# A change to a kernel

A Trainium2 kernel in Tile for eight cores. Each change is traced through the code before it is run; then its result is given, and at the end why.

## The inputs

From the reference program:

~~~python
kernel_name = 'mk_seq_preln_d1_jaxref_r4_d73c2d'
_drawn_inputs = setup_float32
def setup_float32(seed: int=0):
    np.random.seed(seed)
    _w = jnp.asarray
    def _L0_attn_setup():
        import jax, jax.numpy as jnp
        import numpy as np
        D_MODEL = 256
        NUM_HEADS = 16
        B, S = (1, 1024)
        key = jax.random.key(0)
        kx, kq, kk, kv, ko = jax.random.split(key, 5)
        std = (1.0 / D_MODEL) ** 0.5
        def trunc(k):
            return std * jax.random.truncated_normal(k, -3.0, 3.0, (D_MODEL, D_MODEL), dtype=jnp.float32)
        return {'x': jax.random.normal(kx, (B, S, D_MODEL), dtype=jnp.float32), 'W_Q': trunc(kq), 'W_K': trunc(kk), 'W_V': trunc(kv), 'W_O': trunc(ko)}
    _L0_attn_in = _L0_attn_setup()
    def _L0_ffn_setup():
        import jax, jax.numpy as jnp
        import numpy as np
        HIDDEN = 256
        MOE_FF = 128
        SHARED_FF = 704
        NUM_EXPERTS = 16
        TOP_K = 2
        NORM_TOPK = True
        key = jax.random.key(0)
        ks = jax.random.split(key, 8)
        s = 0.02
        return {'layer_input': jax.random.normal(ks[0], (1, 512, HIDDEN), dtype=jnp.float32), 'gate_w': jax.random.normal(ks[1], (NUM_EXPERTS, HIDDEN), dtype=jnp.float32) * s, 'w_gate_up': jax.random.normal(ks[2], (NUM_EXPERTS, HIDDEN, 2 * MOE_FF), dtype=jnp.float32) * s, 'w_down': jax.random.normal(ks[3], (NUM_EXPERTS, MOE_FF, HIDDEN), dtype=jnp.float32) * s, 'shared_w_gate': jax.random.normal(ks[4], (SHARED_FF, HIDDEN), dtype=jnp.float32) * s, 'shared_w_up': jax.random.normal(ks[5], (SHARED_FF, HIDDEN), dtype=jnp.float32) * s, 'shared_w_down': jax.random.normal(ks[6], (HIDDEN, SHARED_FF), dtype=jnp.float32) * s, 'shared_gate_w': jax.random.normal(ks[7], (1, HIDDEN), dtype=jnp.float32) * s}
    _L0_ffn_in = _L0_ffn_setup()
    _d = {'L0_attn_x': _L0_attn_in['x'], 'L0_attn_W_Q': _L0_attn_in['W_Q'], 'L0_attn_W_K': _L0_attn_in['W_K'], 'L0_attn_W_V': _L0_attn_in['W_V'], 'L0_attn_W_O': _L0_attn_in['W_O'], 'L0_ffn_gate_w': _L0_ffn_in['gate_w'], 'L0_ffn_w_gate_up': _L0_ffn_in['w_gate_up'], 'L0_ffn_w_down': _L0_ffn_in['w_down'], 'L0_ffn_shared_w_gate': _L0_ffn_in['shared_w_gate'], 'L0_ffn_shared_w_up': _L0_ffn_in['shared_w_up'], 'L0_ffn_shared_w_down': _L0_ffn_in['shared_w_down'], 'L0_ffn_shared_gate_w': _L0_ffn_in['shared_gate_w']}
    _x0 = _d['L0_attn_x']
    _d['L0_attn_x'] = jax.random.normal(jax.random.fold_in(jax.random.key(0), 1), (8, 512, 256), dtype=_x0.dtype)
    del _x0
    return _d
def setup_float32(seed=0):
    import zlib
    import numpy as np
    out = dict(_drawn_inputs(seed))
    spreads = {}
    factors = {'L0_ffn_gate_w': 7.261,
     'L0_ffn_w_gate_up': 6.734,
     'L0_ffn_w_down': 6.73,
     'L0_ffn_shared_w_gate': 4.117,
     'L0_ffn_shared_w_up': 4.06,
     'L0_ffn_shared_w_down': 4.078,
     'L0_ffn_shared_gate_w': 8.0}
    for name, (base, spread) in spreads.items():
        noise = np.random.default_rng([zlib.crc32(name.encode()), seed]).standard_normal(out[name].shape)
        drawn = base * np.exp(spread * noise) if base else spread * noise
        out[name] = jnp.asarray(drawn.astype(out[name].dtype))
    for name, factor in factors.items():
        out[name] = (out[name] * factor).astype(out[name].dtype)
    return out
def setup_inputs():
    return {k: jnp.asarray(v).astype(jnp.bfloat16) for k, v in setup_float32(0).items()}
~~~

## The kernel

This version passes the check below.

~~~python
from contextlib import ExitStack
import concourse.bass as bass
import concourse.tile as tile
from concourse import mybir
from concourse.masks import make_identity
BF = mybir.dt.bfloat16
HF = mybir.dt.float16
F32 = mybir.dt.float32
ALU = mybir.AluOpType
ACT = mybir.ActivationFunctionType
P = 128
S = 512
D = 256
NT = 4
H = 16
E = 16
FF = 704
FB = 6
EPS = 1e-5
DEN_MIN = 1e-20
DEN_MAX = 1e30
BIG = 3.0e38
SILU_FROM = 2
GUARD = 128
FLAG = (0, 16, 0, 0)
def input_shard_spec():
    return {"L0_attn_x": (("core_a", "core_b", "hbm"), None, None)}
class Kernel:
    def __init__(self, tc, ins, outs, ctx):
        self.tc, self.nc, self.ins, self.out = tc, tc.nc, ins, outs[0]
        self.kept = {}
        self.late = []
        self.redo = False
        self.pool = ctx.enter_context(tc.tile_pool(name="main", bufs=1))
        self.wk = ctx.enter_context(tc.tile_pool(name="work", bufs=2))
        self.dram = ctx.enter_context(tc.tile_pool(name="dram", bufs=1, space=bass.MemoryType.DRAM))
        self.ps = ctx.enter_context(tc.tile_pool(name="ps", bufs=1, space=bass.MemoryType.PSUM))
    def sb(self, shape, dt, name):
        if name not in self.kept:
            self.kept[name] = self.pool.tile(shape, dt, name=name)
        return self.kept[name]
    def gu(self, shape, dt):
        return self.ps.tile(shape, dt, name="gu", bufs=2)
    def one(self, shape, dt):
        return self.ps.tile(shape, dt, name="acc", bufs=1)
    def sc(self, shape, dt):
        return self.ps.tile(shape, dt, name="sc", bufs=4)
    def load(self):
        nc, ins, sb = self.nc, self.ins, self.sb
        self.x = sb([P, NT, D], BF, "x")
        nc.sync.dma_start(out=self.x[:], in_=ins["L0_attn_x"][0].rearrange("(i p) d -> p i d", p=P))
        self.wraw = {}
        for k, eng in (("K", nc.scalar), ("Q", nc.scalar), ("V", nc.sync), ("O", nc.sync)):
            t = sb([P, 2, D], BF, "w" + k)
            eng.dma_start(out=t[:], in_=ins["L0_attn_W_" + k].rearrange("(t p) d -> p t d", p=P))
            self.wraw[k] = t
        self.gw = sb([32, D], BF, "gw")
        nc.vector.memset(self.gw[:], 0.0)
        nc.sync.dma_start(out=self.gw[0:E, :], in_=ins["L0_ffn_gate_w"][:, :])
        nc.sync.dma_start(out=self.gw[E : E + 1, :], in_=ins["L0_ffn_shared_gate_w"][:, :])
        self.sgr = sb([P, FB, D], BF, "sgr")
        self.sur = sb([P, FB, D], BF, "sur")
        for t, k in ((self.sgr, "L0_ffn_shared_w_gate"), (self.sur, "L0_ffn_shared_w_up")):
            nc.sync.dma_start(out=t[:, 0:5, :], in_=ins[k][0:640, :].rearrange("(t p) d -> p t d", p=P))
            nc.sync.dma_start(out=t[0:64, 5, :], in_=ins[k][640:FF, :])
        self.sdr = sb([P, 2, FF], BF, "sdr")
        nc.sync.dma_start(out=self.sdr[:], in_=ins["L0_ffn_shared_w_down"].rearrange("(t p) f -> p t f", p=P))
        self.wgu = sb([P, E, 2, 256], BF, "wgu")
        self.wdn = sb([P, E, D], BF, "wdn")
        for q in range(4):
            for e in range(4 * q, 4 * q + 4, 2):
                nc.sync.dma_start(
                    out=self.wgu[:, e : e + 2],
                    in_=ins["L0_ffn_w_gate_up"][e : e + 2].rearrange("e (k p) f -> p e k f", p=P),
                )
            nc.sync.dma_start(
                out=self.wdn[:, 4 * q : 4 * q + 4],
                in_=ins["L0_ffn_w_down"][4 * q : 4 * q + 4].rearrange("e f d -> f e d"),
            )
    def warm(self, n):
        nc = self.nc
        if not hasattr(self, "z"):
            self.z = self.sb([P, 256], BF, "warm")
            nc.vector.memset(self.z[:], 0.0)
        pm = self.ps.tile([P, D], F32, name="acc", bufs=1)
        for _ in range(n):
            nc.tensor.matmul(pm[:], lhsT=self.z[:, 0:P], rhs=self.z[:], start=True, stop=True)
    def constants(self):
        nc, sb = self.nc, self.sb
        self.ident = sb([P, P], BF, "ident")
        make_identity(nc, self.ident[:])
        self.idh = sb([P, P], HF, "idh")
        nc.vector.tensor_copy(self.idh[:], self.ident[:])
        nc.vector.memset(sb([P, 1], BF, "one")[:], 1.0)
        self.mhalf = sb([P, NT], F32, "mhalf")
        nc.vector.memset(self.mhalf[:], -0.5)
        self.eps = sb([P, NT], F32, "eps")
        nc.vector.memset(self.eps[:], EPS)
        self.wqT = sb([P, 2, H, 32], BF, "wqT")
        self.wkT = sb([P, 2, H, 32], BF, "wkT")
        nc.vector.memset(self.wqT[:], 0.0)
        nc.vector.memset(self.wkT[:], 0.0)
        self.vaug = sb([P, NT, H, 17], HF, "vaug")
        nc.vector.memset(self.vaug[:, :, :, 16:17], 1.0)
        self.causal = sb([P, P], BF, "causal")
        nc.gpsimd.memset(self.causal[:], 1.0)
        nc.gpsimd.affine_select(
            out=self.causal[:], in_=self.causal[:], pattern=[[1, P]],
            compare_op=ALU.is_ge, fill=0.0, base=0, channel_multiplier=-1,
        )
        self.sgT = sb([P, 2, FB * P], BF, "sgT")
        self.suT = sb([P, 2, FB * P], BF, "suT")
        self.sdT = sb([P, FB, D], BF, "sdT")
        for t in (self.sgT, self.suT):
            nc.gpsimd.memset(t[:, :, FF:], 0.0)
        nc.gpsimd.memset(self.sdT[64:P, FB - 1, :], 0.0)
        self.rep = [sb([P, 8], F32, f"rep{p}") for p in range(NT)]
        for p in range(NT):
            nc.gpsimd.memset(self.rep[p][:], BIG)
    def stats(self, x, n, tag, between=None):
        nc = self.nc
        st = self.wk.tile([P, n, 6], F32, name=tag + "st")
        mv = self.wk.tile([P, n, 2], F32, name=tag + "mv")
        rs = self.wk.tile([P, n], F32, name=tag + "rs")
        for i in range(n):
            nc.vector.bn_stats(out=st[:, i, :], in_=x[:, i, :])
            if between and i == 1:
                between()
        for i in range(n):
            nc.vector.bn_aggr(out=mv[:, i, :], in_=st[:, i, :])
        nc.gpsimd.tensor_tensor(out=rs[:], in0=mv[:, :, 1], in1=self.eps[:, 0:n], op=ALU.add)
        nc.gpsimd.tensor_tensor(out=rs[:], in0=rs[:], in1=self.mhalf[:, 0:n], op=ALU.pow)
        return mv, rs
    def transposes(self, pt, pieces, ident=None):
        ident = ident or self.ident
        for i, src in pieces:
            r, c = src.shape
            self.nc.tensor.transpose(pt[0:c, i, 0:r], src, ident[0:r, 0:r])
    def ln1(self):
        sb, nc = self.sb, self.nc
        self.stat = [None] * NT
        self.xn = sb([P, NT, D], HF, "xn")
        for lo, hi in ((0, 1), (1, NT)):
            mv, rs = self.stats(self.x[:, lo:hi], hi - lo, f"ln1{lo}", (lambda: self.norm1(0)) if lo else None)
            for i in range(lo, hi):
                self.stat[i] = (mv[:, i - lo, 0:1], rs[:, i - lo : i - lo + 1])
        self.wvT = sb([P, 2, D], BF, "wvT")
        self.woT = sb([P, 2, D], BF, "woT")
        self.qT = [sb([P, 4, P], HF, f"qT{t}") for t in range(NT)]
        self.kT = [sb([P, 4, P], HF, f"kT{t}") for t in range(NT)]
    def norm1(self, t):
        self.nc.vector.tensor_scalar(
            out=self.xn[:, t, :], in0=self.x[:, t, :], scalar1=self.stat[t][0], scalar2=self.stat[t][1],
            op0=ALU.subtract, op1=ALU.mult,
        )
    def qkv_weights(self, k, alloc):
        nc, w = self.nc, self.wraw[k]
        pt = alloc([P, 8, P], BF)
        self.transposes(pt, [(2 * dk + o, w[:, o, dk * P : (dk + 1) * P]) for dk in range(2) for o in range(2)])
        yield
        if k in "QK":
            dst = self.wqT if k == "Q" else self.wkT
            for dk in range(2):
                nc.scalar.copy(
                    dst[:, dk, :, 0:16], pt[:, 2 * dk : 2 * dk + 2, :].rearrange("p t (h e) -> p (t h) e", e=16)
                )
        else:
            dst = self.wvT if k == "V" else self.woT
            nc.scalar.copy(dst[:].rearrange("p a b -> p (a b)"), pt[:, 0:4, :].rearrange("p a b -> p (a b)"))
        yield
    def qkv(self, t):
        nc, xn = self.nc, self.xn
        pt = self.sc([P, 8, P], HF)
        self.transposes(pt, [(dk, xn[:, t, dk * P : (dk + 1) * P]) for dk in range(2)], self.idh)
        yield
        xnT = self.wk.tile([P, 2, P], HF, name="xnT", bufs=4)
        (nc.scalar.copy if t >= 2 else nc.vector.tensor_copy)(xnT[:], pt[:, 0:2, :])
        yield
        for wT, dst in ((self.wkT, self.kT), (self.wqT, self.qT)):
            pm = self.sc([P, 4, P], F32)
            for g in range(4):
                for dk in range(2):
                    nc.tensor.matmul(
                        pm[:, g, :], lhsT=wT[:, dk, 4 * g : 4 * g + 4, :].rearrange("p h e -> p (h e)"),
                        rhs=xnT[:, dk, :], start=dk == 0, stop=dk == 1,
                    )
            if dst is self.qT or t == 1:
                nc.scalar.copy(dst[t][:], pm[:])
            else:
                nc.vector.tensor_copy(dst[t][:], pm[:])
        pm = self.sc([P, S], F32)
        for dk in range(2):
            nc.tensor.matmul(
                pm[:, 0:D], lhsT=xnT[:, dk, :], rhs=self.wvT[:, dk, :], start=dk == 0, stop=dk == 1,
            )
        nc.scalar.copy(self.vaug[:, t, :, 0:16], pm[:, 0:D].rearrange("p (h e) -> p h e", e=16))
        yield
    def gate_weights(self):
        nc = self.nc
        self.gwT = self.sb([P, 2, 32], BF, "gwT")
        pt = self.gu([P, 8, P], BF)
        self.transposes(pt, [(dk, self.gw[:, dk * P : (dk + 1) * P]) for dk in range(2)])
        yield
        nc.vector.tensor_copy(self.gwT[:], pt[:, 0:2, 0:32])
        yield
    def up_weights(self, src, dst, dk):
        pt = self.gu([P, 8, P], BF)
        self.transposes(pt, [(f, src[0 : P if f < 5 else 64, f, dk * P : (dk + 1) * P]) for f in range(FB)])
        yield
        self.nc.vector.tensor_copy(dst[:, dk, 0:FF], pt[:].rearrange("p a b -> p (a b)")[:, 0:FF])
        yield
    def down_weights(self, f0):
        nc = self.nc
        pt = self.gu([P, 8, P], BF)
        self.transposes(
            pt,
            [
                ((f - f0) * 2 + t, self.sdr[:, t, f * P : f * P + (P if f < 5 else 64)])
                for f in range(f0, f0 + 3) for t in range(2)
            ],
        )
        yield
        n = 3 if f0 == 0 else 2
        nc.vector.tensor_copy(
            self.sdT[:, f0 : f0 + n, :].rearrange("p f d -> p (f d)"),
            pt[:, 0 : 2 * n, :].rearrange("p a b -> p (a b)"),
        )
        if f0:
            nc.vector.tensor_copy(self.sdT[0:64, 5, :], pt[0:64, 4:6, :].rearrange("p a b -> p (a b)"))
        yield
    GS = (4, 2, 1, 1)
    def scores(self, p, m):
        nc = self.nc
        nb, gs = p + 1, self.GS[p]
        scs = [self.sc([P, gs, nb, P], F32) for _ in range(4)]
        for gi in range(gs):
            for kt in range(nb):
                for j in range(4):
                    r = slice(32 * j, 32 * j + 32)
                    nc.tensor.matmul(
                        scs[j][:, gi, kt, :], lhsT=self.kT[kt][r, m * gs + gi, :], rhs=self.qT[p][r, m * gs + gi, :],
                        start=True, stop=True,
                    )
        self.pr[p, m] = self.wk.tile([P, 4, gs, nb, P], BF, name="pr", bufs=3)
        self.scs = scs
    def exps(self, p, m, js):
        nc, pr, gs = self.nc, self.pr[p, m], self.GS[p]
        for j in js:
            nc.scalar.activation(out=pr[:, j], in_=self.scs[j][:], func=ACT.Exp, scale=0.25)
            if p == 0:
                nc.vector.tensor_tensor(
                    out=pr[:, j, :, p, :], in0=pr[:, j, :, p, :],
                    in1=self.causal[:].unsqueeze(1).to_broadcast([P, gs, P]), op=ALU.mult,
                )
    def mask(self, p, m, j):
        pr = self.pr[p, m]
        self.nc.gpsimd.affine_select(
            out=pr[:, j : j + 2, :, p, :], in_=pr[:, j : j + 2, :, p, :], pattern=[[0, 2], [0, self.GS[p]], [1, P]],
            compare_op=ALU.is_ge, fill=0.0, base=0, channel_multiplier=-1,
        )
    def values(self, p, m):
        nc = self.nc
        nb, gs = p + 1, self.GS[p]
        if m == 0:
            self.py[p] = self.ps.tile([P, H, 17], F32, name="py", bufs=1)
        py = self.py[p]
        pr = self.pr[p, m]
        for j in range(4):
            for gi in range(gs):
                h = 4 * (m * gs + gi) + j
                for kt in range(nb):
                    nc.tensor.matmul(
                        py[:, h, :], lhsT=pr[:, j, gi, kt, :], rhs=self.vaug[:, kt, h, :],
                        start=m == 0 and j == 0 and gi == 0 and kt == 0, stop=kt == nb - 1, skip_group_check=True,
                    )
    def safe(self, p, py):
        nc = self.nc
        ok = self.wk.tile([P, H], F32, name="ok")
        nc.vector.tensor_scalar(out=ok[:], in0=py[:, :, 16], scalar1=DEN_MAX, scalar2=None, op0=ALU.is_le)
        nc.vector.scalar_tensor_tensor(
            out=self.sb([P, NT, H], BF, "flags")[:, p, :], in0=py[:, :, 16], scalar=DEN_MIN, in1=ok[:],
            op0=ALU.is_ge, op1=ALU.mult,
        )
    def count_safe(self, every):
        nc = self.nc
        pf = self.sc([1, 8], F32)
        nc.tensor.matmul(pf[:], lhsT=self.sb([P, 1], BF, "one")[:], rhs=every[:, :, D], start=True, stop=True)
        yield
        self.count = self.sb([1, 1], mybir.dt.int32, "count")
        nc.vector.tensor_reduce(out=self.count[:], in_=pf[:], axis=mybir.AxisListType.X, op=ALU.min)
        yield
    def subtract_max(self):
        nc, wk = self.nc, self.wk
        kb = self.sb([P, 4], F32, "kb")
        kc = self.sb([P, 1], F32, "kc")
        nc.gpsimd.memset(kb[:], 0.0)
        nc.gpsimd.affine_select(
            out=kb[:], in_=kb[:], pattern=[[-32, 4]], compare_op=ALU.not_equal, fill=64.0, base=-16,
            channel_multiplier=1,
        )
        nc.vector.tensor_reduce(out=kc[:], in_=kb[:], axis=mybir.AxisListType.X, op=ALU.add)
        fut = self.sb([P, P], F32, "future")
        nc.gpsimd.memset(fut[:], 0.0)
        nc.gpsimd.affine_select(
            out=fut[:], in_=fut[:], pattern=[[-1, P]], compare_op=ALU.is_ge, fill=-BIG, base=0, channel_multiplier=1,
        )
        for p in range(NT):
            nb = p + 1
            mm = wk.tile([P, 4, 4, 32], HF, name="mm")
            nc.vector.memset(mm[:], 0.0)
            for g in range(4):
                for j in range(4):
                    r = slice(32 * j, 32 * j + 32)
                    sc = self.sc([P, nb, P], F32)
                    for kt in range(nb):
                        nc.tensor.matmul(
                            sc[:, kt, :], lhsT=self.qT[p][r, g, :], rhs=self.kT[kt][r, g, :], start=True, stop=True
                        )
                    dg = wk.tile([P, P], F32, name="dg")
                    mx = wk.tile([P, 2], F32, name="mx")
                    nc.vector.tensor_tensor(out=dg[:], in0=sc[:, p, :], in1=fut[:], op=ALU.add)
                    nc.vector.tensor_reduce(out=mx[:, 0:1], in_=dg[:], axis=mybir.AxisListType.X, op=ALU.max)
                    if p:
                        nc.vector.tensor_reduce(
                            out=mx[:, 1:2], in_=sc[:, 0:p, :], axis=mybir.AxisListType.XY, op=ALU.max
                        )
                        nc.vector.tensor_tensor(out=mx[:, 0:1], in0=mx[:, 0:1], in1=mx[:, 1:2], op=ALU.max)
                    nc.vector.tensor_scalar(
                        out=mm[:, g, j, 16:17], in0=mx[:, 0:1], scalar1=-1.0 / 64, scalar2=None, op0=ALU.mult
                    )
            pt = self.sc([P, 4, P], HF)
            self.transposes(
                pt, [(g, mm[:, g].rearrange("p a b -> p (a b)")) for g in range(4)], self.idh
            )
            nc.vector.tensor_tensor(out=self.qT[p][:], in0=self.qT[p][:], in1=pt[:], op=ALU.add)
        for t in range(NT):
            nc.vector.tensor_scalar(
                out=self.kT[t][:], in0=self.kT[t][:], scalar1=kc[:], scalar2=None, op0=ALU.add
            )
    def once_more(self, send, store):
        self.redo = True
        self.subtract_max()
        for p in range(NT):
            for m in range(4 // self.GS[p]):
                self.scores(p, m)
                self.exps(p, m, range(4))
                if p:
                    self.mask(p, m, 0)
                    self.mask(p, m, 2)
                self.values(p, m)
            for _ in self.chain(p):
                pass
            for u in range(len(self.UNITS)):
                self.gate(p, u)
                self.up(p, u)
                self.flush()
                self.down(p, u, 0)
                self.down(p, u, 1)
            send(p)
        for p in range(NT):
            store(p)
        self.redo = False
    def chain(self, p):
        nc, wk = self.nc, self.wk
        py = self.py[p]
        alloc = self.one if p == 0 else self.sc
        if not self.redo and p < NT - 1:
            self.safe(p, py)
        rd = wk.tile([P, H], F32, name="rd")
        nc.vector.reciprocal(out=rd[:], in_=py[:, :, 16])
        yn = wk.tile([P, H, 16], HF, name="yn")
        nc.vector.tensor_tensor(
            out=yn[:], in0=py[:, :, 0:16], in1=rd[:].unsqueeze(2).to_broadcast([P, H, 16]), op=ALU.mult
        )
        yield
        yf = yn[:].rearrange("p h e -> p (h e)")
        pt = alloc([P, 4, P], HF)
        self.transposes(pt, [(dk, yf[:, dk * P : (dk + 1) * P]) for dk in range(2)], self.idh)
        yield
        yT = wk.tile([P, 2, P], HF, name="yT")
        nc.vector.tensor_copy(yT[:], pt[:, 0:2, :])
        yield
        po = alloc([P, D], F32)
        for g in range(2):
            nc.tensor.matmul(po[:], lhsT=yT[:, g, :], rhs=self.woT[:, g, :], start=g == 0, stop=g == 1)
        yield
        x1 = self.sb([P, 1, D], F32, f"x1_{p}")
        nc.vector.tensor_tensor(out=x1[:, 0, :], in0=po[:], in1=self.x[:, p, :], op=ALU.add)
        mv, rs = self.stats(x1, 1, "ln2")
        yield
        xh = wk.tile([P, D], HF, name="xh")
        nc.vector.tensor_scalar(
            out=xh[:], in0=x1[:, 0, :], scalar1=mv[:, 0, 0:1], scalar2=rs[:, 0:1], op0=ALU.subtract, op1=ALU.mult
        )
        yield
        pt = alloc([P, 4, P], HF)
        self.transposes(pt, [(dk, xh[:, dk * P : (dk + 1) * P]) for dk in range(2)], self.idh)
        yield
        xT = self.sb([P, 2, P], HF, f"xT_{p}")
        nc.vector.tensor_copy(xT[:], pt[:, 0:2, :])
        w2 = self.sb([P, 2], F32, f"w2_{p}")
        cB = self.sb([P, E, P], BF, f"cB_{p}")
        self.st[p] = (x1, xT, w2, cB)
        yield
        pl = alloc([P, 32], F32)
        for i in range(2):
            nc.tensor.matmul(pl[:], lhsT=xT[:, i, :], rhs=self.gwT[:, i, :], start=i == 0, stop=i == 1)
        yield
        lg = wk.tile([P, 32], F32, name="lg")
        top = wk.tile([P, 8], F32, name="top")
        mr = wk.tile([P, E], F32, name="mr")
        th = wk.tile([P, 2], F32, name="th")
        tn = wk.tile([P, 1], F32, name="tn")
        m1 = wk.tile([P, E], F32, name="m1")
        cb = wk.tile([P, E], BF, name="cb")
        f = 0.5 if p < SILU_FROM else 1.0
        nc.vector.tensor_copy(lg[:], pl[:])
        nc.vector.max(out=top[:], in_=lg[:, 0:E])
        nc.vector.tensor_tensor(out=lg[:, E + 1 : E + 2], in0=top[:, 1:2], in1=top[:, 0:1], op=ALU.subtract)
        nc.scalar.activation(out=th[:], in_=lg[:, E : E + 2], func=ACT.Tanh, scale=0.5)
        nc.vector.tensor_copy(self.rep[p][:, 0:2], top[:, 0:2])
        nc.vector.match_replace(out=mr[:], in_to_replace=self.rep[p][:], in_values=lg[:, 0:E], imm_value=-BIG)
        yield
        nc.vector.tensor_scalar(
            out=w2[:], in0=th[:], scalar1=0.5 * f, scalar2=0.5 * f, op0=ALU.mult, op1=ALU.add
        )
        nc.vector.tensor_scalar(out=tn[:], in0=th[:, 1:2], scalar1=-f, scalar2=None, op0=ALU.mult)
        nc.vector.tensor_scalar(
            out=mr[:], in0=mr[:], scalar1=-BIG, scalar2=w2[:, 1:2], op0=ALU.is_equal, op1=ALU.mult
        )
        nc.vector.tensor_scalar(
            out=m1[:], in0=lg[:, 0:E], scalar1=top[:, 0:1], scalar2=tn[:, 0:1], op0=ALU.is_equal, op1=ALU.mult
        )
        nc.vector.tensor_tensor(out=cb[:], in0=mr[:], in1=m1[:], op=ALU.add)
        yield
        if p == 0:
            pb = self.sc([P, 4, P], F32)
            for e in range(4):
                nc.tensor.matmul(
                    pb[:, e, :], lhsT=cb[:, e : e + 1].to_broadcast([P, P]), rhs=self.ident[:], start=True, stop=True
                )
            nc.scalar.copy(cB[:, 0:4, :], pb[:])
        e0 = 0 if p else 4
        pc = alloc([P, 4, P], BF)
        self.transposes(pc, [(0, cb[:])])
        yield
        cT = wk.tile([E, P], BF, name="cT")
        nc.vector.tensor_copy(cT[:], pc[0:E, 0, :])
        if f"cd_{p}" not in self.kept:
            self.kept[f"cd_{p}"] = self.dram.tile([E, P], BF, name=f"cd_{p}")
        cd = self.kept[f"cd_{p}"]
        nc.sync.dma_start(out=cd[:], in_=cT[:])
        nc.sync.dma_start(out=cB[:, e0:], in_=cd[e0:].partition_broadcast(P))
        yield
    UNITS = [("s", 0, 3), ("s", 3, 3)] + [("e", e, 4) for e in range(0, E, 4)]
    def up_mm(self, p, u, gi, part=None):
        kind, b, n = self.UNITS[u]
        xT = self.st[p][1]
        ps = (self.sc if p >= SILU_FROM and u % 2 else self.gu)([P, 4, P], F32)
        for i in part or range(n):
            for dk in range(2):
                if kind == "s":
                    w = (self.sgT, self.suT)[gi][:, dk, (b + i) * P : (b + i + 1) * P]
                else:
                    w = self.wgu[:, b + i, dk, gi * P : (gi + 1) * P]
                self.nc.tensor.matmul(ps[:, i, :], lhsT=w, rhs=xT[:, dk, :], start=dk == 0, stop=dk == 1)
        return ps
    def gate(self, p, u):
        kind, b, n = self.UNITS[u]
        g = self.up_mm(p, u, 0)
        t = self.wk.tile([P, 4, P], BF, name="t", bufs=4)
        if p < SILU_FROM:
            tg = self.wk.tile([P, 4, P], HF, name="tg", bufs=2)
            self.nc.scalar.activation(out=tg[:, 0:n], in_=g[:, 0:n], func=ACT.Tanh, scale=0.5)
            self.nc.vector.scalar_tensor_tensor(
                out=t[:, 0:n], in0=tg[:, 0:n], scalar=1.0, in1=g[:, 0:n], op0=ALU.add, op1=ALU.mult
            )
        else:
            self.nc.scalar.activation(out=t[:, 0:n], in_=g[:, 0:n], func=ACT.Silu)
        if kind == "e" and p == NT - 1:
            tc = self.wk.tile([P, 4, P], BF, name="tc", bufs=3)
            self.nc.vector.tensor_tensor(out=tc[:], in0=t[:], in1=self.st[p][3][:, b : b + 4, :], op=ALU.mult)
            t = tc
        self.t[p, u] = t
    def up(self, p, u):
        nc = self.nc
        kind, b, n = self.UNITS[u]
        t = self.t[p, u]
        if p == NT - 1 and u == len(self.UNITS) - 1:
            self.h[p, u] = h = [self.wk.tile([P, 2, P], BF, name=f"h{i}", bufs=1) for i in range(2)]
            for i in range(2):
                ups = self.up_mm(p, u, 1, range(2 * i, 2 * i + 2))
                nc.vector.tensor_tensor(
                    out=h[i][:], in0=ups[:, 2 * i : 2 * i + 2], in1=t[:, 2 * i : 2 * i + 2], op=ALU.mult
                )
            return
        ups = self.up_mm(p, u, 1)
        h = self.wk.tile([P, 4, P], BF, name="h", bufs=4)
        self.h[p, u] = h
        if kind == "s" or p == NT - 1:
            nc.vector.tensor_tensor(out=h[:, 0:n], in0=ups[:, 0:n], in1=t[:, 0:n], op=ALU.mult)
            return
        cu = self.wk.tile([P, 4, P], BF, name="cu", bufs=3)
        nc.vector.tensor_tensor(out=cu[:], in0=ups[:], in1=self.st[p][3][:, b : b + 4, :], op=ALU.mult)
        self.late.append((h, t, cu))
    def flush(self):
        for h, t, cu in self.late:
            for i in (0, 2):
                self.nc.gpsimd.tensor_tensor(
                    out=h[:, i : i + 2], in0=t[:, i : i + 2], in1=cu[:, i : i + 2], op=ALU.mult
                )
        self.late = []
    def down(self, p, u, half):
        nc, wk = self.nc, self.wk
        x1, xT, w2, cB = self.st[p]
        kind, b, m = self.UNITS[u]
        h = self.h[p, u]
        if b == 0 and half == 0:
            self.acc = self.ps.tile([P, D], F32, name="py" if p >= 2 and kind == "s" else "acc", bufs=1)
        acc = self.acc
        n = FB if kind == "s" else E
        for i in (range(0, 2), range(2, m))[half]:
            wd = self.sdT[:, b + i, :] if kind == "s" else self.wdn[:, b + i, :]
            hi = h[i // 2][:, i % 2, :] if isinstance(h, list) else h[:, i, :]
            nc.tensor.matmul(acc[:], lhsT=hi, rhs=wd, start=b + i == 0, stop=b + i == n - 1)
        if half == 1 and kind == "s" and b + m == FB:
            self.r = self.sb([P, D], F32, f"r{p % 2}")
            nc.vector.scalar_tensor_tensor(
                out=self.r[:], in0=acc[:], scalar=w2[:, 0:1], in1=x1[:, 0, :], op0=ALU.mult, op1=ALU.add
            )
        if half == 1 and kind == "e" and b + m == E:
            ob = self.ob[p] = self.sb([P, D + FLAG[p]], BF, f"ob_{p}")
            nc.vector.tensor_tensor(out=ob[:, 0:D], in0=acc[:], in1=self.r[:], op=ALU.add)
def kernel(tc, ins, outs):
    nc = tc.nc
    with ExitStack() as ctx:
        k = Kernel(tc, ins, outs, ctx)
        k.py, k.st, k.ob, k.pr, k.h, k.t = {}, {}, {}, {}, {}, {}
        every = [k.sb([P, 8, D + FLAG[p % NT]], BF, f"every_{p}") for p in range(2 * NT)]
        cc = ctx.enter_context(
            tc.collective(replica_groups=[list(range(8))], shared_outs=[e[:] for e in every], sems=2 * NT)
        )
        ctx.enter_context(tc.manual_schedule())
        k.warm(18)
        k.load()
        k.constants()
        nc.vector.memset(k.sb([P, D + FLAG[1]], BF, "ob_1")[:], 0.0)
        k.ln1()
        gens = {}
        def go(name):
            if name not in gens:
                kind, i = name[:-1], name[-1]
                gens[name] = {
                    "w": lambda: k.qkv_weights(i, k.sc if i == "V" else k.gu),
                    "q": lambda: k.qkv(int(i)),
                    "gw": lambda: k.gate_weights(),
                    "sg": lambda: k.up_weights(k.sgr, k.sgT, int(i)),
                    "su": lambda: k.up_weights(k.sur, k.suT, int(i)),
                    "sd": lambda: k.down_weights(3 * int(i)),
                    "c": lambda: k.chain(int(i)),
                    "k": lambda: k.count_safe(every[1]),
                }[kind]()
            next(gens[name])
        def do(text):
            for w in text.split():
                if w == "W":
                    k.warm(4)
                elif w == "S":
                    k.safe(3, k.py[3])
                elif w == "F":
                    fl = k.sb([P, D + FLAG[1]], BF, "ob_1")
                    nc.vector.tensor_reduce(
                        out=fl[:, D : D + 1], in_=k.sb([P, NT, H], BF, "flags")[:], axis=mybir.AxisListType.XY, op=ALU.min
                    )
                elif w[0] in "ABEMn":
                    {
                        "A": k.scores,
                        "B": k.values,
                        "E": lambda p, m, j=None: k.exps(p, m, range(4) if j is None else (j, j + 1)),
                        "M": k.mask,
                        "n": k.norm1,
                    }[w[0]](*(int(i) for i in w[1:]))
                else:
                    go(w)
        incs = {}
        def send(i):
            incs[i] = cc.remote_dma_broadcast_einops(
                every[i][:], k.ob[i % NT][:], remote_sem=cc.sems[i], repeat="R p f -> S p R f"
            )
        def store(i):
            p = i % NT
            cc.wait_inc(cc.sems[i], incs[i], acquire=[every[i][:]])
            nc.sync.dma_start(
                out=k.out[:, p * P : (p + 1) * P, :].rearrange("r p d -> p r d"), in_=every[i][:, :, 0:D]
            )
        do("wK wK wQ wQ q0 wV q0 wV gw0 gw0 n1 q0 q1 q1 wO wO A00 E00 n2 n3 q1 sg0 sg1 B00")
        do("c0 sg0 A10 E10 W c0 c0 sg1 c0 su0 su1 M100 M102 c0 su0 A11 E11 su1 sd0 c0 c0 sd0 B10 c0 sd1 c0 M110 M112 sd1")
        NU = 6
        N = 2 * NU * NT
        LAG = 4
        pre, mid, side = ({n: [] for n in range(N + LAG)} for _ in range(3))
        side[0] += ["q2", "q3", "q2", "q3", "c0", "B11"]
        pre[1] += ["c0"]
        side[1] += ["q2"]
        side[2] += ["c0"]
        pre[3] += ["c0"]
        side[3] += ["q3"]
        for p, halves in ((2, (4, 6, 8, 10)), (3, (12, 16, 18, 22))):
            for m, n in enumerate(halves):
                side[n] += [f"A{p}{m}", f"E{p}{m}0"]
                pre[n + 1] += [f"E{p}{m}2", f"M{p}{m}0", f"M{p}{m}2"]
                side[n + 3].append(f"B{p}{m}")
        for p, when in (
            (1, "p2 s3 p4 s5 p6 s6 m8 p9 s9 p10 s10 m12 p13"),
            (2, "p14 s14 p15 s15 p16 s16 s17 p18 s19 p20 s20 s21 p22"),
            (3, "p26 s27 p28 s28 p29 s29 s30 p31 s31 p32 s32 s33 p34"),
        ):
            for w in when.split():
                {"p": pre, "s": side, "m": mid}[w[0]][int(w[1:])].append(f"c{p}")
        pre[26].append("S")
        pre[26].append("F")
        side[42].append("k0")
        pre[43].append("k0")
        sent = []
        for n in range(N + LAG):
            do(" ".join(pre[n]))
            k.flush()
            if n >= LAG:
                p, u = divmod((n - LAG) // 2, NU)
                k.down(p, u, (n - LAG) % 2)
                if u == NU - 1 and (n - LAG) % 2:
                    send(p)
                    sent.append((n, p))
            if sent and (n >= sent[0][0] + 6 or n == N + LAG - 1):
                store(sent.pop(0)[1])
            if n < N:
                p, u = divmod(n // 2, NU)
                (k.up if n % 2 else k.gate)(p, u)
            do(" ".join(mid[n] + side[n]))
        count = nc.values_load(
            k.count[0:1, 0:1], min_val=0, max_val=P, skip_runtime_bounds_check_because="a count of partitions, only compared"
        )
        with tc.If(count < GUARD):
            k.once_more(lambda p: send(NT + p), lambda p: store(NT + p))
~~~

## The check

Each version is built for the chip and then run in the instruction-level simulator with its race detector on. The run must end, and the outputs must be finite and agree with the reference within bounds. A version can fail by a data race, a semaphore race, a deadlock, NaN or inf, wrong values, a read of memory that it has not written, or a refusal by the build. The simulator fills memory that was never written with NaN and refuses most reads of bytes that still belong to an earlier tile. Tile gives a tile its slot at its first write; tiles of one tag take their slots in the order in which the code first writes them, while other ready work may be reordered; a deadlock over slots is found when the kernel is built.

## Change 1, to the kernel above

~~~diff
--- before.py
+++ after.py
@@ -258,11 +258,15 @@
             out=pr[:, j : j + 2, :, p, :], in_=pr[:, j : j + 2, :, p, :], pattern=[[0, 2], [0, self.GS[p]], [1, P]],
             compare_op=ALU.is_ge, fill=0.0, base=0, channel_multiplier=-1,
         )
+    def new_py(self, p):
+        bank = self.ps.tile([P, S], F32, name="py", bufs=1)
+        self.py[p] = bank[:, 0 : H * 17].rearrange("p (h e) -> p h e", e=17)
+        self.rest[p] = bank[:, H * 17 :]
     def values(self, p, m):
         nc = self.nc
         nb, gs = p + 1, self.GS[p]
-        if m == 0:
-            self.py[p] = self.ps.tile([P, H, 17], F32, name="py", bufs=1)
+        if m == 0 and p < 2:
+            self.new_py(p)
         py = self.py[p]
         pr = self.pr[p, m]
         for j in range(4):
@@ -372,13 +376,20 @@
         nc.vector.tensor_tensor(
             out=yn[:], in0=py[:, :, 0:16], in1=rd[:].unsqueeze(2).to_broadcast([P, H, 16]), op=ALU.mult
         )
-        yield
+        if p in (1, 2):
+            self.new_py(p + 1)
+        yield
+        def small(n, dt):
+            if p not in (1, 2):
+                return alloc([P, n], dt)[:]
+            rest = self.rest[p + 1]
+            return rest[:, 0:n] if dt == F32 else rest[:, 0 : n // 2].bitcast(dt)
         yf = yn[:].rearrange("p h e -> p (h e)")
-        pt = alloc([P, 4, P], HF)
+        pt = small(2 * P, HF).rearrange("p (a b) -> p a b", b=P)
         self.transposes(pt, [(dk, yf[:, dk * P : (dk + 1) * P]) for dk in range(2)], self.idh)
         yield
         yT = wk.tile([P, 2, P], HF, name="yT")
-        nc.vector.tensor_copy(yT[:], pt[:, 0:2, :])
+        nc.vector.tensor_copy(yT[:], pt)
         yield
         po = alloc([P, D], F32)
         for g in range(2):
@@ -393,18 +404,18 @@
             out=xh[:], in0=x1[:, 0, :], scalar1=mv[:, 0, 0:1], scalar2=rs[:, 0:1], op0=ALU.subtract, op1=ALU.mult
         )
         yield
-        pt = alloc([P, 4, P], HF)
+        pt = small(2 * P, HF).rearrange("p (a b) -> p a b", b=P)
         self.transposes(pt, [(dk, xh[:, dk * P : (dk + 1) * P]) for dk in range(2)], self.idh)
         yield
         xT = self.sb([P, 2, P], HF, f"xT_{p}")
-        nc.vector.tensor_copy(xT[:], pt[:, 0:2, :])
+        nc.vector.tensor_copy(xT[:], pt)
         w2 = self.sb([P, 2], F32, f"w2_{p}")
         cB = self.sb([P, E, P], BF, f"cB_{p}")
         self.st[p] = (x1, xT, w2, cB)
         yield
-        pl = alloc([P, 32], F32)
+        pl = small(32, F32)
         for i in range(2):
-            nc.tensor.matmul(pl[:], lhsT=xT[:, i, :], rhs=self.gwT[:, i, :], start=i == 0, stop=i == 1)
+            nc.tensor.matmul(pl, lhsT=xT[:, i, :], rhs=self.gwT[:, i, :], start=i == 0, stop=i == 1)
         yield
         lg = wk.tile([P, 32], F32, name="lg")
         top = wk.tile([P, 8], F32, name="top")
@@ -414,7 +425,7 @@
         m1 = wk.tile([P, E], F32, name="m1")
         cb = wk.tile([P, E], BF, name="cb")
         f = 0.5 if p < SILU_FROM else 1.0
-        nc.vector.tensor_copy(lg[:], pl[:])
+        nc.vector.tensor_copy(lg[:], pl)
         nc.vector.max(out=top[:], in_=lg[:, 0:E])
         nc.vector.tensor_tensor(out=lg[:, E + 1 : E + 2], in0=top[:, 1:2], in1=top[:, 0:1], op=ALU.subtract)
         nc.scalar.activation(out=th[:], in_=lg[:, E : E + 2], func=ACT.Tanh, scale=0.5)
@@ -441,7 +452,7 @@
                 )
             nc.scalar.copy(cB[:, 0:4, :], pb[:])
         e0 = 0 if p else 4
-        pc = alloc([P, 4, P], BF)
+        pc = small(P, BF).unsqueeze(1)
         self.transposes(pc, [(0, cb[:])])
         yield
         cT = wk.tile([E, P], BF, name="cT")
@@ -516,7 +527,7 @@
         kind, b, m = self.UNITS[u]
         h = self.h[p, u]
         if b == 0 and half == 0:
-            self.acc = self.ps.tile([P, D], F32, name="py" if p >= 2 and kind == "s" else "acc", bufs=1)
+            self.acc = self.ps.tile([P, D], F32, name="py" if p >= 2 and kind == "s" and not self.redo else "acc", bufs=1)
         acc = self.acc
         n = FB if kind == "s" else E
         for i in (range(0, 2), range(2, m))[half]:
@@ -535,7 +546,7 @@
     nc = tc.nc
     with ExitStack() as ctx:
         k = Kernel(tc, ins, outs, ctx)
-        k.py, k.st, k.ob, k.pr, k.h, k.t = {}, {}, {}, {}, {}, {}
+        k.py, k.rest, k.st, k.ob, k.pr, k.h, k.t = {}, {}, {}, {}, {}, {}, {}
         every = [k.sb([P, 8, D + FLAG[p % NT]], BF, f"every_{p}") for p in range(2 * NT)]
         cc = ctx.enter_context(
             tc.collective(replica_groups=[list(range(8))], shared_outs=[e[:] for e in every], sems=2 * NT)
@@ -605,20 +616,20 @@
         side[2] += ["c0"]
         pre[3] += ["c0"]
         side[3] += ["q3"]
-        for p, halves in ((2, (4, 6, 8, 10)), (3, (12, 16, 18, 22))):
+        for p, halves in ((2, (4, 6, 8, 10)), (3, (12, 14, 18, 20))):
             for m, n in enumerate(halves):
                 side[n] += [f"A{p}{m}", f"E{p}{m}0"]
                 pre[n + 1] += [f"E{p}{m}2", f"M{p}{m}0", f"M{p}{m}2"]
                 side[n + 3].append(f"B{p}{m}")
         for p, when in (
-            (1, "p2 s3 p4 s5 p6 s6 m8 p9 s9 p10 s10 m12 p13"),
-            (2, "p14 s14 p15 s15 p16 s16 s17 p18 s19 p20 s20 s21 p22"),
-            (3, "p26 s27 p28 s28 p29 s29 s30 p31 s31 p32 s32 s33 p34"),
+            (1, "p2 s3 p4 s5 p6 s6 s8 p9 s9 p10 s10 s12 p13"),
+            (2, "p14 s15 p16 s17 p18 s18 s20 p21 s21 p22 s22 s23 p24"),
+            (3, "p24 s25 p26 s27 p28 s28 s30 p31 s31 p32 s32 s33 p34"),
         ):
             for w in when.split():
                 {"p": pre, "s": side, "m": mid}[w[0]][int(w[1:])].append(f"c{p}")
-        pre[26].append("S")
-        pre[26].append("F")
+        pre[24].append("S")
+        pre[25].append("F")
         side[42].append("k0")
         pre[43].append("k0")
         sent = []
~~~

### Trace

1. Hunks in the diff's order.
- `new_py` takes a whole `[P, S]` F32 tile of tag `py` and keeps two views: `py[p]`, columns 0–271, and `rest[p]`, columns 272–511.
- `values` calls it only for p 0 and 1.
- `chain(1)` and `chain(2)` call it for p+1 after `yn`.
- `small` gives the two pairs of transposes, `pl` and `pc` a piece of `rest[p + 1]` for p 1 and 2, else a smaller `alloc` tile.
- `down` uses `acc` when `redo` is set.
- `k.rest` is made.
- Scores of p=3 move to 12, 14, 18, 20, the lists for c1, c2 and c3 change, S moves to 24 and F to 25.

2. Space and shapes. The tags take gu 2 + sc 4 + acc 1 + py 1 = 8 banks, as before, and 512 F32 is exactly 2 KiB. `rest` has 240 columns. `small(2 * P, HF)` takes 128 F32 columns, which is 256 HF elements; `small(32, F32)` takes 32; `small(P, BF)` takes 64. All fit. `po` needs 256 and stays on `alloc`. The rest begins at byte 1088, a multiple of 4, and the transposes write unit-step runs of 128 two-byte elements, so each pair fills one aligned word, as the Trainium skill's PSUM page requires for 2-byte transposes.

3. Operand forms. `pt` is `[P, 2, P]`, indexed as `pt[0:c, i, 0:r]` with i 0 or 1, and copied whole into a `[P, 2, P]` tile. `pc` is `[P, 1, P]`; the transpose fills `[0:16, 0, 0:128]` and `cT` reads `pc[0:E, 0, :]`. No unwritten byte is read. Whether `bitcast` exists on such a view rests on the library and is not printed; its use fits the shapes.

4. The chain has thirteen segments: yn, pt, yT, po, x1, xh, pt, xT, pl, lg, cb, pc, cT. The lists for c1, c2 and c3 each hold thirteen entries. Thus c1: seg 1 p2, 2 s3, 3 p4, 4 s5, 5 p6, 7 s8, 8 p9, 9 s9, 10 p10, 12 s12, 13 p13. For c2: 1 p14, 2 s15, 3 p16, 4 s17, 5 p18, 7 s20, 8 p21, 9 s21, 10 p22, 12 s23, 13 p24.

5. Does `py[p]` exist before `values` uses it? `py[2]` comes at p2 and B20 runs at side 4+3=7. `py[3]` comes at p14 and B30 runs at side 15. Both exist, and `rest[2]` and `rest[3]` come with them.

6. Are the written bits spoiled, now that chain writes and head sums share a bank? B20 to B23 run at 7, 9, 11, 13, with `start` only on the first matmul of m=0. Between those calls stand the c1 transposes at 8 and 12 and `pl` at 9, whose `start=i == 0` clears the bank's bits. A head h = 4*(m*gs+gi)+j is visited once, and its `for kt in range(nb)` loop runs unbroken inside one `values` call. A clear between calls therefore falls between heads: finished heads keep their data, and later heads find clear bits and overwrite on kt=0, then add. The skill says clearing touches bits and not data, and that matmuls complete in program order.

7. The reverse direction: B20's `start` clears bits over `rest[2]`. The first pt was written at s3 and read at p4, before 7. `pl` has its i=0 and i=1 matmuls adjacent, so no clear falls between them. In side 9 the list holds B21 first and c1 after. For p=3: side 15 holds B30 then pt; B31 is at 17, B32 at 21 before `pl`, B33 at 23 before `pc`. No data in the rest is overwritten, since columns are disjoint.

8. Could TensorE write the heads while VectorE reads the rest of that bank? The pieces are views of one tile, and Tile serialises any same-bank pair of two engines within a tensor. For example the p9 read of pt comes before B21 in the code and B21 then waits for it. The TensorE writes here all span full-height operands, not different row tiles.

9. Slots of tag `py`, one buffer, in first-write order: py0, py1, py2, py3, then `acc` of p=2 at n=28 and of p=3 at n=40.
- py1 is last read in c1 seg 1 at p2; py2 is first written at s3.
- py2 is last read by c1's cT at p13 and c2's yn at p14; py3 is first written by B30 at side 15.
- py3's last readers are c2's cT, c3's yn and S, all in `pre[24]`, after B33 at 23; `down(2, 0, 0)` at 28 follows.
Every release depends only on earlier code, so no cycle forms.

10. Slots of `sc`, four buffers, all taken by each `scores`. c1's `po` at s5 is read at p6, before A21 at side 6. c2's `po` at s17 is read at p18, before A32 at side 18. A31 at 14 is drained by E at side 14 and pre 15. A33 at 20 is drained at pre 21. c3's pieces at 25 to 34 hold one slot, while `up_mm` reads its own at once. `pr` has three: A31 at 14 takes the slot of pr[2,2], whose B ran at 11; A33 at 20 takes that of pr[3,0], whose B ran at 15.

11. Are later readers still served? `gate(1, 0)` at 12 needs `st[1]`, set at p9; `gate(2, 0)` at 24 needs p21; `gate(3, 0)` at 36 needs p31. cB of p=2 is sent at p24 and read by `up(2, 2)` at 29. S fills flags row 3 in pre 24 after c3's first segment, F reduces all four in pre 25, and `send(1)` occurs at n=27. The flag is in place.

12. The second pass. `values(2, 0)` finds the `py[2]` renewed by `chain(1)` in the same pass, and `chain(2)` makes py3 and writes its rest. An `acc` of tag `py` in `down(2, …)` would then wait on py3, which B30 fills only later. `and not self.redo` sends it to `acc`, whose previous tiles are already finished. That question closes on the changed line itself.

13. Weighing. No order, slot, bit or shape was found broken. The riskiest new access is the `pl` pair, whose `start` clears bits in the bank holding half-finished `py`; the unbroken `for kt in range(nb)` loop with one visit per head closes it. What remains is the builder's acceptance of the bitcast view. The forecast is a pass.

Verdict before the run: it passes the check (chance of passing: 86 in 100).

### Result

The version passed the check.

## Why change 1 passed

A near version deadlocked:

~~~text
concourse.bass_interp.DeadlockException: Deadlock detected!
Tile py_3326 (needed by I-3327, InstMatmult from kernel.py::536) is waiting for a slot of tag 'py' (without tag= or offset=, a tile's tag is its name) of pool 'ps' (bufs=1); all of that tag's slots are held by py_3262.
If the tiles on a line above must be live at the same time, raise bufs= for their tag or give some of them another tag.
Core 0, ins I-3328, InstMatmult from kernel.py::536 deadlocked waiting for instruction I-3327, InstMatmult from kernel.py::536 to start in instruction I-3328
[cut]
~~~

From that version to this one:

~~~diff
--- before.py
+++ after.py
@@ -528,5 +528,5 @@
         h = self.h[p, u]
         if b == 0 and half == 0:
-            self.acc = self.ps.tile([P, D], F32, name="py" if p >= 2 and kind == "s" else "acc", bufs=1)
+            self.acc = self.ps.tile([P, D], F32, name="py" if p >= 2 and kind == "s" and not self.redo else "acc", bufs=1)
         acc = self.acc
         n = FB if kind == "s" else E
~~~

The weakest place is slot order of tag `py`, which has `bufs=1`. After the change `chain(2)` calls `self.new_py(p + 1)`. In `once_more` its transposes write `rest[3]` first, so py3 holds the slot before `values(3, ...)` fills its heads; in the main pass B30 stands ahead of those transposes at side 15 and takes the slot.

In the main pass this is safe: B33 is issued at 23, the last readers (c2's cT, c3's yn, S) are in `pre[24]`, and `down(2, 0, 0)` comes at 28.

In `once_more` the order differs: `chain(2)`, then all of `down(2, ...)`, then `values(3, ...)`. A shared accumulator named `py` would wait for py3, which is released only after accesses written later. The clause `and not self.redo` sends that accumulator to `acc`.

The near version lacks only that clause. Its message names py_3326, needed by a matmul and waiting for the slot held by py_3262. Line 536, counted from the hunk that starts at 528, is the matmul of `down` into `acc`. The clause acts only in `once_more`, and there only p 2 reaches `down` with tag `py` while the next head tile is already written, so these are the `down(2, 0, 0)` accumulator and py3.

The kernel before the change had the same choice of tag without the clause. There `values` made the tile at `m == 0`, so in `once_more` no py3 existed during `down(2, ...)`.

The message gives the one-slot rule; the code gives the order. Tile found the cycle while building, so no program reaches a chip.

The trace in hindsight. The forecast was right. Step 12 decided it: it names py3 as the tile a `py` accumulator in `down(2, …)` would await and closes on the added clause; the near run shows that failure. Step 9 settles the main pass.



The pass settles the doubt left in steps 3 and 13: the builder accepts the `bitcast` view. Step 3 rested on unprinted library behaviour and said so. The written-bits argument of steps 6 and 7 stands on the skill's PSUM page; on a chip it is not run.

To carry over. When a change makes the next iteration's tile early in a one-slot tag, check every other user of that tag between its first write and its last access, separately in each issue order, the fallback loop included.
